# A change to a kernel

A Trainium2 kernel in raw Bass. Each change is traced through the code before it is run; then its result is given, and at the end why.

## The inputs

From the reference program:

~~~python
kernel_name = 'mk_sandwich_d1_jaxref_r4_75e187'
~~~

The reference program's inputs, by name, type and shape:

~~~text
L0_attn_hidden_states: float32 [8, 512, 1024]
L0_attn_Wq: float32 [1024, 1024]
L0_attn_Wk: float32 [1024, 1024]
L0_attn_Wv: float32 [1024, 1024]
L0_attn_Wo: float32 [1024, 1024]
L0_ffn_weight: float32 [1024, 1024]
L0_ffn_bias: float32 [1024]
L0_ffn_lora_A: float32 [3, 16, 1024]
L0_ffn_lora_B: float32 [3, 1024, 16]
L0_ffn_lora_start_indices: int32 [4]
~~~

## The kernel

This version passes the check below. Parts that the changes do not touch are left out, as marked.

~~~python
from contextlib import ExitStack
import concourse.bass as bass
from concourse import mybir
ALU = mybir.AluOpType
ACT = mybir.ActivationFunctionType
AX = mybir.AxisListType
F32 = mybir.dt.float32
F16 = mybir.dt.float16
I32 = mybir.dt.int32
ABSMAX = bass.bass_isa.ReduceOp.absmax
PART = 128
B, S, D = 8, 512, 1024
HEADS, HD = 16, 64
KT = D // PART
ST = S // PART
PAIRS = HEADS // 2
TILES = B * ST
NLORA, RANK, NSEG = 3, 16, 4
LR = NLORA * RANK
LOW_ROW = 64
CHUNKS, KC = 4, KT // 4
EPS = 1e-5
XS = 2.0 ** 10
XS2 = XS ** -2
V_DOWN = 2.0 ** -20
QK_DOWN = 2.0 ** -21
T_DOWN = 2.0 ** -20
ONE = 2.0 ** 14
P_LOG = 9.704060527839234
NEG = -1e30
LOWEST = -3e38
Q_ORDER = (3, 2, 0, 1)
S_OFF = {3: 0, 2: 512, 0: 896, 1: 1024}
S_LEN = 1280
BLOCKS = [(j, kt) for j in Q_ORDER for kt in range(j + 1)]
PT_GROUPS = ((0, 4), (4, 8), (8, 10))
BANK_Q, BANK_K, BANK_S, BANK_PT, BANK_O = 0, 1, 2, 5, 7
BANK_FF, BANK_AO, BANK_T, BANK_TR = 0, 2, 4, 5
C_ID = 0
C_MASK = C_ID + 128
C_COS = C_MASK + 512
C_SIN = C_COS + 512
C_BIASROW = C_SIN + 512
C_TB = C_BIASROW + 1
C_CODE = C_TB + TILES
C_HALF = C_CODE + 1
C_LEN = C_HALF + 4
W_V, W_Q, W_K, W_O, W_F = range(5)
def sandwich_kernel(nc, x, wq, wk, wv, wo, wf, bias, lora_a, lora_b, starts, consts, out):
# ... lines 50 to 54 left out
    attn = nc.dram_tensor("attn_scratch", (B * S, D), F32, kind="Internal").ap()
    attn_pairs = attn.rearrange("(b t p) (h c) -> b h p t c", b=B, p=PART, h=PAIRS)
    attn_tiles = attn.rearrange("(i p) d -> i p d", p=PART)
    with ExitStack() as ctx:
        def sb(name, shape, dt):
            return ctx.enter_context(nc.sbuf_tensor(name, shape, dt))
        def sem(name):
            return ctx.enter_context(nc.semaphore(name))
        region = [sb(f"region{i}", [PART, KT, 2, D], F16) for i in range(3)]
        w_dst = {W_V: region[2], W_Q: region[0], W_K: region[1], W_O: region[2], W_F: region[0]}
        arena1 = sb("arena1", [PART, 9216], F32)
# ... lines 66 to 70 left out
        w_raw = {W_V: raw1, W_Q: raw_r1, W_K: raw1, W_O: raw2, W_F: raw2}
        x_ring = arena2[:, 0:4096].rearrange("p (t d) -> p t d", t=ST)
        def half(ap, shape):
            return ap.bitcast(F16).rearrange(shape[0], **shape[1])
# ... lines 75 to 87 left out
        con = sb("con", [PART, C_LEN], F32)
# ... lines 89 to 100 left out
        w_part = sb("w_part", [PART, 5, CHUNKS], F32)
        w_pmax = sb("w_pmax", [PART, 8], F32)
        w_max = sb("w_max", [PART, 8], F32)
        expo_i = sb("expo_i", [PART, 8], I32)
        expo = sb("expo", [PART, 12], F32)
        field = sb("field", [PART, 2], F32)
        field_i = sb("field_i", [PART, 1], I32)
        pow2 = sb("pow2", [PART, 16], F32)
        S_SM, S_NEG, S_KAPPA, S_A, S_B, S_BIAS, S_KF, S_ROWS, S_NOTBIAS = range(5, 14)
# ... lines 110 to 116 left out
        y_out = r1f[:, 4096:6144].rearrange("p (a d) -> p a d", a=2)
        o_t = half(r1f[:, 6144:7168], ("p (k h t) -> p k h t", dict(k=KT, h=2)))
        xn2_t = half(r1f[:, 7168:8192], ("p (k h t) -> p k h t", dict(k=KT, h=2)))
        u1 = arena1[:, 0:1024]
        u2 = arena1[:, 1024:2048]
        xn2 = arena1[:, 2048:3072]
        b_raw = arena1[:, 3072:4096]
        b_split = half(arena1[:, 4096:5120], ("p (h n) -> p h n", dict(h=2)))
        a_raw = arena1[:, 5120:5120 + KT * LR].rearrange("p (k r) -> p k r", k=KT)
        a_split = half(arena1[:, 5504:5504 + KT * LR], ("p (k h r) -> p k h r", dict(k=KT, h=2)))
        t_f = arena1[0:LR, 5888:6016]
        t_stack = arena1[:, 6016:6080].bitcast(F16)
        ps = ctx.enter_context(nc.psum_tensor("ps", [PART, 8, 512], F32))
        ps_o = ps[:, BANK_O, :].rearrange("p (t c) -> p t c", t=ST)
        const_in = sem("const_in")
        raw_in = [[sem(f"raw_in_{w}_{c}") for c in range(CHUNKS)] for w in range(5)]
        x_in = [sem(f"x_in{t}") for t in range(ST)]
        lora_in = sem("lora_in")
        o_stored = [sem(f"o_stored{a}") for a in range(2)]
        part_max_done = sem("part_max_done")
        pmax_done = sem("pmax_done")
        max_done = sem("max_done")
        scale_done = sem("scale_done")
        w_high_done = sem("w_high_done")
        w_low_done = sem("w_low_done")
# ... lines 142 to 149 left out
        xt_low = sem("xt_low")
# ... lines 151 to 154 left out
        qk_high = sem("qk_high")
        qk_low = sem("qk_low")
        v_done = sem("v_done")
        v_high = sem("v_high")
        v_low = sem("v_low")
# ... lines 160 to 215 left out
        def need(eng, semaphore, count):
            if isinstance(count, int) and count <= 0:
                return
            eng.wait_ge(semaphore, count)
        def over_batches(eng, body):
            body(0, 0)
            with eng.Fori(0, (B - 2) // 2) as it:
                body(2 * it + 1, 1)
                body(2 * it + 2, 2)
            body(B - 1, B - 1)
        def over_tiles(eng, body):
            for i in range(4):
                body(i, i, i // 2)
            with eng.Fori(0, (TILES - 6) // 2) as it:
                body(2 * it + 4, 4, it + 2)
                body(2 * it + 5, 5, it + 2)
            for i in range(TILES - 2, TILES + 2):
                body(i, i, i // 2)
        block = ctx.enter_context(nc.Block())
        @block.sync
        def _(sp):
            sp.dma_start(con[:, :], consts).then_inc(const_in, 16)
            sp.dma_start(starts_i[:, :], starts).then_inc(const_in, 16)
            def load_raw(w, c):
                sp.dma_start(w_raw[w][:, KC * c:KC * (c + 1), :],
                             raw_dram[w][:, KC * c:KC * (c + 1), :]).then_inc(raw_in[w][c], 16)
            for t in range(ST):
                sp.dma_start(x_ring[:, t, :], x_v[0, t]).then_inc(x_in[t], 16)
            for w in (W_V, W_Q):
                for c in range(CHUNKS):
                    load_raw(w, c)
            for c in range(CHUNKS):
                sp.wait_ge(w_low_done, CHUNKS * W_V + c + 1)
                load_raw(W_K, c)
            def batch(b, kind):
                if kind < B - 1:
                    for t in range(ST):
                        sp.wait_ge(xt_done, 8 * b + 2 * t + 2)
                        sp.dma_start(x_ring[:, t, :], x_v[b + 1, t]).then_inc(x_in[t], 16)
                else:
                    sp.wait_ge(xt_done, 8 * B)
                    sp.wait_ge(qk_done, 2 * PAIRS * (B - 1))
                    sp.wait_ge(v_done, 8 * (B - 1))
                    for c in range(CHUNKS):
                        load_raw(W_O, c)
                if kind > 0:
                    sp.wait_ge(o_ready, 16 * b)
                    sp.dma_start(attn_pairs[b - 1, PAIRS - 1], o_pair[:, 1]).then_inc(o_stored[1], 16)
                for p in range(PAIRS - 1):
                    if kind == B - 1 and p == 5:
                        for c in range(CHUNKS):
                            sp.wait_ge(w_low_done, CHUNKS * W_O + c + 1)
                            load_raw(W_F, c)
                    sp.wait_ge(o_ready, 16 * b + 2 * p + 2)
                    sp.dma_start(attn_pairs[b, p], o_pair[:, p % 2]).then_inc(o_stored[p % 2], 16)
# ... lines 271 to 280 left out
            def load_tile(i, a):
                sp.dma_start(o_in[:, a], attn_tiles[i]).then_inc(o_tile_in[a], 16)
# ... lines 283 to 300 left out
        @block.tensor
        def _(pe):
            mm = nc.tensor.matmul
            def x_transposes(ring_t, hh, b_count):
                need(pe, xt_low, b_count)
                for k in range(4):
                    last = nc.tensor.transpose(ps[:, BANK_K, 128 * k:128 * k + 128],
                                               x_ring[:, ring_t, 512 * hh + 128 * k:512 * hh + 128 * k + 128],
                                               ident)
                last.then_inc(xt_done, 1)
            def qk_product(which, pair, par, ks):
                w, bank = region[which], (BANK_Q, BANK_K)[which]
                cols = slice(128 * pair, 128 * pair + 128)
                for k in ks:
                    o = ps[:, bank, :]
                    mm(o, w[:, k, 0, cols], xnt[par][:, k, 0, :], start=(k == 0), stop=False)
                    mm(o, w[:, k, 0, cols], xnt[par][:, k, 1, :], start=False, stop=False)
                    last = mm(o, w[:, k, 1, cols], xnt[par][:, k, 0, :], start=False, stop=(k == KT - 1))
                if ks[-1] == KT - 1:
                    last.then_inc(qk_done, 1)
            def v_product(t, h8, par, ks):
                cols = slice(512 * h8, 512 * h8 + 512)
                tok = slice(128 * t, 128 * t + 128)
                for k in ks:
                    o = ps[:, BANK_Q, :]
                    mm(o, xnt[par][:, k, 0, tok], region[2][:, k, 0, cols], start=(k == 0), stop=False)
                    mm(o, xnt[par][:, k, 0, tok], region[2][:, k, 1, cols], start=False, stop=False)
                    last = mm(o, xnt[par][:, k, 1, tok], region[2][:, k, 0, cols], start=False, stop=(k == KT - 1))
                if ks[-1] == KT - 1:
                    last.then_inc(v_done, 1)
            def pt_group(g, a):
                first, end = PT_GROUPS[g]
                for n in range(first, end):
                    j, kt = BLOCKS[n]
                    last = nc.tensor.transpose(ps[:, BANK_PT + g % 2, 128 * (n - first):128 * (n - first) + 128],
                                               scores[:, a, S_OFF[j] + 128 * kt:S_OFF[j] + 128 * kt + 128], ident)
                last.then_inc(pt_done, 1)
            def score_products(a, par):
                hrow = slice(64 * a, 64 * a + 64)
                for j in Q_ORDER:
                    n = 128 * (j + 1)
                    qs = slice(128 * j, 128 * j + 128)
                    flat = ps[:, BANK_S:BANK_S + 3, :].rearrange("p b n -> p (b n)")
                    o = flat[:, S_OFF[j]:S_OFF[j] + n]
                    mm(o, q_stack[:, par, a, qs], k_stack[:, par, a, 0:n], start=True, stop=False)
                    last = mm(o, q_stack[hrow, par, a, qs], k_low[hrow, par, 0:n], start=False, stop=True)
                    if j != 2:
                        last.then_inc(s_done, 1)
            def pv_products(head):
                for n, (j, kt) in enumerate(BLOCKS):
                    mm(ps_o[:, j, :], pt[:, 0, n, :], v_split[:, kt, head, :], start=(kt == 0), stop=False)
                    last = mm(ps_o[:, j, 0:HD], pt[:, 1, n, :], v_split[:, kt, head, 0:HD], start=False,
                              stop=(kt == j))
                last.then_inc(pv_done, 1)
            pe.wait_ge(const_in, 32)
            for t in range(ST):
                pe.wait_ge(xn_done, t + 1)
                for hh in range(2):
                    x_transposes(t, hh, 2 * t + hh)
            pe.wait_ge(xt_low, 8)
            for t in range(ST):
                if t == 0:
                    for c in range(CHUNKS):
                        pe.wait_ge(w_low_done, CHUNKS * W_V + c + 1)
                        v_product(0, 0, 0, range(KC * c, KC * (c + 1)))
                else:
                    pe.wait_ge(v_low, t)
                    v_product(t, 0, 0, range(KT))
            pe.wait_ge(v_low, ST)
            for which, w in ((0, W_Q), (1, W_K)):
                for c in range(CHUNKS):
                    pe.wait_ge(w_low_done, CHUNKS * w + c + 1)
                    qk_product(which, 0, 0, range(KC * c, KC * (c + 1)))
            def head_slot(b, kind, p, a):
                first, last_b = kind == 0, kind == B - 1
                bp = kind % 2
                g = 16 * b + 2 * p + a
# ... lines 378 to 392 left out
                def late_transposes():
                    if prev:
                        need(pe, pt_low, 3 * g - 2)
                        pt_group(2, 1 - a)
                def pv():
                    if prev:
                        head = (2 * p + a - 1) % HEADS
                        need(pe, pt_high, 3 * g)
                        need(pe, pt_low, 3 * g)
                        if 0 < 2 * p + a:
                            need(pe, v_low, 8 * b + (4 if head < 8 else 8))
                        need(pe, o_added, g - 1)
                        pv_products(head)
# ... lines 406 to 440 left out
            def batch(b, kind):
                for p in range(PAIRS):
                    for a in range(2):
                        head_slot(b, kind, p, a)
# ... lines 445 to 456 left out
            def tile_transposes(src, done):
                for hh in range(2):
                    for k in range(4):
                        last = nc.tensor.transpose(ps[:, BANK_TR + hh, 128 * k:128 * k + 128],
                                                   src[:, 512 * hh + 128 * k:512 * hh + 128 * k + 128], ident)
                    last.then_inc(done, 1)
            def product(act_t, w, bank, last_one):
                for k in range(KT):
                    for hl, wl in ((0, 0), (0, 1), (1, 0)):
                        for c in range(2):
                            final = last_one and k == KT - 1 and hl == 1
                            last = mm(ps[:, bank + c, :], act_t[:, k, hl, :], w[:, k, wl, 512 * c:512 * c + 512],
                                      start=(k == 0 and hl == 0 and wl == 0), stop=final)
                return last
# ... lines 471 to 515 left out
        def _(dve):
            v = nc.vector
            steps = [0]
            def chained(ins):
                steps[0] += 1
                ins.then_inc(dve_step, 1)
                dve.wait_ge(dve_step, steps[0])
            def part_max(w, c):
                dve.wait_ge(raw_in[w][c], 16)
                v.tensor_reduce(w_part[:, w, c:c + 1], w_raw[w][:, KC * c:KC * (c + 1), :], AX.XY, ALU.max,
                                apply_absolute_value=True).then_inc(part_max_done, 1)
            def join_max(w):
                dve.wait_ge(part_max_done, CHUNKS * (w + 1))
                v.tensor_reduce(w_pmax[:, w:w + 1], w_part[:, w, :], AX.X, ALU.max).then_inc(pmax_done, 1)
            def exponents(first, n):
                cols = slice(first, first + n)
                chained(v.tensor_scalar(expo_i[:, cols], w_max[:, cols].bitcast(I32), 23, None,
                                        ALU.logical_shift_right))
                chained(v.tensor_scalar(expo[:, cols], expo_i[:, cols], 30.0, None, ALU.max))
            def power(col, src, sign, plus):
                chained(v.tensor_scalar(field[:, 0:1], src, float(sign), float(plus), ALU.mult, ALU.add))
                chained(v.tensor_scalar(field_i[:, 0:1], field[:, 0:1], 1.0, 254.0, ALU.max, ALU.min))
                chained(v.tensor_scalar(pow2[:, col:col + 1].bitcast(I32), field_i[:, 0:1], 23, None,
                                        ALU.logical_shift_left))
            def weight_scale(w):
                dve.wait_ge(max_done, w + 1)
                exponents(w, 1)
                power(w, expo[:, w:w + 1], -1, 268)
                v.tensor_copy(pow2[:, 15:16], pow2[:, w:w + 1]).then_inc(scale_done, 1)
            def split_low(w, c):
                dve.wait_ge(w_high_done, CHUNKS * w + c + 1)
                ks = slice(KC * c, KC * (c + 1))
                v.scalar_tensor_tensor(w_dst[w][:, ks, 1, :], w_raw[w][:, ks, :], pow2[:, w:w + 1],
                                       w_dst[w][:, ks, 0, :], ALU.mult, ALU.subtract).then_inc(w_low_done, 1)
            def ln_stats(t, n):
                for c in range(2):
                    v.bn_stats(bn[:, t, c, :], x_ring[:, t, 512 * c:512 * c + 512]).then_inc(bn_done, 1)
                need(dve, bn_done, 2 * n + 2)
                v.nop(nofuse=True)
                v.bn_aggr(mean_var[:, t, :], bn[:, t, :, :].rearrange("p a b -> p (a b)")).then_inc(meanvar_done, 1)
                need(dve, meanvar_done, n + 1)
                v.tensor_scalar(var_s[:, t:t + 1], mean_var[:, t, 1:2], EPS, XS2, ALU.add,
                                ALU.mult).then_inc(var_done, 1)
            def ln_apply(t, n):
                need(dve, rstd_done, n + 1)
                v.tensor_scalar(x_ring[:, t, :], x_ring[:, t, :], mean_var[:, t, 0:1], rstd[:, t:t + 1],
                                ALU.subtract, ALU.mult).then_inc(xn_done, 1)
            def xt_evac(t, hh, par, n):
                need(dve, xt_high, n + 1)
                dst = xnt[par][:, 4 * hh:4 * hh + 4, :, 128 * t:128 * t + 128]
                v.tensor_tensor(dst[:, :, 1, :], ps[:, BANK_K, :].rearrange("p (k t) -> p k t", k=4),
                                dst[:, :, 0, :], ALU.subtract).then_inc(xt_low, 1)
            def v_evac(t, h8, n):
                need(dve, v_high, n + 1)
                dst = v_split[:, t, 8 * h8:8 * h8 + 8, :]
                v.scalar_tensor_tensor(dst[:, :, HD:2 * HD], ps[:, BANK_Q, :].rearrange("p (h c) -> p h c", h=8),
                                       V_DOWN, dst[:, :, 0:HD], ALU.mult, ALU.subtract).then_inc(v_low, 1)
            def qk_drain(which, n):
                bank = (BANK_Q, BANK_K)[which]
                need(dve, qk_done, n + 1)
                need(dve, qk_high, n)
                need(dve, qk_low, n)
                v.tensor_tensor(rotated[:, :], ps[:, bank, :], cos_t, ALU.mult)
                v.stream_shuffle(swapped[:, :], ps[:, bank, :], [r ^ 1 for r in range(32)]).then_inc(qk_drained, 1)
            def qk_low_parts(which, par, n):
                need(dve, rot_done, n + 1)
                need(dve, qk_high, n + 1)
                if which == 0:
                    v.tensor_tensor(q_stack[64:128, par, 0, :], rotated[0:64, :], q_stack[0:64, par, 0, :],
                                    ALU.subtract)
                    v.tensor_tensor(q_stack[0:64, par, 1, :], rotated[64:128, :], q_stack[64:128, par, 1, :],
                                    ALU.subtract).then_inc(qk_low, 1)
                else:
                    for a in range(2):
                        rows = slice(64 * a, 64 * a + 64)
                        last = v.tensor_tensor(k_low[rows, par, :], rotated[rows, :], k_stack[rows, par, a, :],
                                               ALU.subtract)
                    last.then_inc(qk_low, 1)
            def pt_evac(grp, h):
                first, end = PT_GROUPS[grp]
                need(dve, pt_high, 3 * h + grp + 1)
                src = ps[:, BANK_PT + grp % 2, 0:128 * (end - first)].rearrange("p (n q) -> p n q", q=PART)
                v.tensor_tensor(pt[:, 1, first:end, :], src, pt[:, 0, first:end, :], ALU.subtract).then_inc(pt_low, 1)
            dve.wait_ge(const_in, 32)
            for t in range(ST):
                dve.wait_ge(x_in[t], 16)
                ln_stats(t, t)
            for t in range(ST):
                ln_apply(t, t)
            for t in range(ST):
                for hh in range(2):
                    xt_evac(t, hh, 0, 2 * t + hh)
            chained(v.tensor_copy(starts_f[:, :], starts_i[:, :]))
            for n in range(NSEG):
                chained(v.tensor_scalar(le[:, n, :], con[0:LR, C_TB:C_TB + TILES], starts_f[:, n:n + 1], None,
# ... lines 611 to 616 left out
            chained(v.tensor_tensor(c3, c3, c2, ALU.mult))
            chained(v.tensor_tensor(c3, c3, c0, ALU.add))
            chained(v.tensor_scalar(adapter[:, :], c3, con[0:LR, C_CODE:C_CODE + 1], None, ALU.is_equal))
            for c in range(CHUNKS):
                part_max(W_V, c)
            join_max(W_V)
            weight_scale(W_V)
            for c in range(CHUNKS):
                split_low(W_V, c)
            for c in range(CHUNKS):
                part_max(W_Q, c)
            join_max(W_Q)
            v_evac(0, 0, 0)
            weight_scale(W_Q)
            for c in range(CHUNKS):
                split_low(W_Q, c)
                if c < 2:
                    v_evac(c + 1, 0, c + 1)
            for c in range(CHUNKS):
                part_max(W_K, c)
            join_max(W_K)
            v_evac(3, 0, 3)
            weight_scale(W_K)
            chained(v.tensor_tensor(expo[:, 8:9], expo[:, W_Q:W_Q + 1], expo[:, W_K:W_K + 1], ALU.add))
            power(S_SM, expo[:, 8:9], 1, -136)
            chained(v.tensor_scalar(pow2[:, S_NEG:S_NEG + 1], pow2[:, S_SM:S_SM + 1], -1.0, None, ALU.mult))
            for c in range(CHUNKS):
                split_low(W_K, c)
            qk_drain(0, 0)
            qk_low_parts(0, 0, 0)
            qk_drain(1, 1)
            qk_low_parts(1, 0, 1)
            def head_slot(b, kind, p, a):
                first, last_b = kind == 0, kind == B - 1
                g = 16 * b + 2 * p + a
# ... lines 652 to 661 left out
                if prev:
                    pt_evac(0, g - 1)
                    pt_evac(1, g - 1)
                for n, j in enumerate(Q_ORDER):
                    width = 128 * (j + 1)
                    flat = ps[:, BANK_S:BANK_S + 3, :].rearrange("p b n -> p (b n)")
                    cols = slice(S_OFF[j], S_OFF[j] + width)
# ... lines 669 to 673 left out
                    v.tensor_tensor_reduce(out=scores[:, a, cols], in0=flat[:, cols], in1=causal[:, 512 - width:512],
                                           scale=1.0, scalar=LOWEST, op0=ALU.add, op1=ALU.max,
                                           accum_out=row_max[:, a, j:j + 1]).then_inc(masked, 1)
                need(dve, masked, 4 * g + 4)
                v.tensor_scalar(exp_bias[:, a, :], row_max[:, a, :], pow2[:, S_NEG:S_NEG + 1], P_LOG, ALU.mult,
                                ALU.add).then_inc(bias_done, 1)
                if a == 1 and has_qk:
                    qk_drain(1, 2 * pr + 3)
                if prev:
                    pt_evac(2, g - 1)
                if a == 0 and has_qk:
                    qk_drain(0, 2 * pr + 2)
                if last_b and p in (1, 2):
                    part_max(W_O, 2 * (p - 1) + a)
# ... lines 688 to 698 left out
                if not last_b and p < 4:
                    if a == 0:
                        need(dve, x_in[p], 16 * (b + 2))
                        ln_stats(p, 4 * b + 4 + p)
                    else:
                        ln_apply(p, 4 * b + 4 + p)
                if prev:
                    h = g - 1
                    need(dve, exp_done, 4 * h + 4)
                    need(dve, o_ready, h)
                    v.reciprocal(row_inv[:, 1 - a, :], row_sum[:, 1 - a, :]).then_inc(inv_done, 1)
                    need(dve, o_copied, h + 1)
                    v.tensor_tensor(o_sum_t[:, :, :], ps_o[:, :, 0:HD], o_low[:, :, :], ALU.add).then_inc(o_added, 1)
                if has_qk:
                    qk_low_parts(a, (p + 1) % 2, 2 * pr + 2 + a)
                if a == 1 and not last_b and p < 4:
                    xt_evac(p, 0, 1 - bp, 8 * b + 8 + 2 * p)
            def batch(b, kind):
                for p in range(PAIRS):
                    for a in range(2):
                        head_slot(b, kind, p, a)
# ... lines 720 to 728 left out
            def low_of(grp, bank, dst, high_done, n, done):
                need(dve, high_done, n)
                ks = slice(4 * grp, 4 * grp + 4)
                v.tensor_tensor(dst[:, ks, 1, :], ps[:, bank, :].rearrange("p (k t) -> p k t", k=4),
                                dst[:, ks, 0, :], ALU.subtract).then_inc(done, 1)
            def stats(src, st, mv, bn_sem, mv_sem, n):
                for c in range(2):
                    v.bn_stats(st[:, c, :], src[c]).then_inc(bn_sem, 1)
                need(dve, bn_sem, 2 * n + 2)
                v.nop(nofuse=True)
                v.bn_aggr(mv[:, :], st[:, :, :].rearrange("p a b -> p (a b)")).then_inc(mv_sem, 1)
                need(dve, mv_sem, n + 1)
            def true_variance(sm, mv, unscale, done, n):
                v.tensor_scalar(sm[:, 3:4], mv[:, 1:2], unscale, unscale, ALU.mult, ALU.mult).then_inc(done, 1)
                need(dve, done, 2 * n + 1)
                v.tensor_scalar(sm[:, 0:1], sm[:, 3:4], EPS, None, ALU.add).then_inc(done, 1)
            def scale_and_shift(sm, mv, unscale, powered, done, n):
                need(dve, powered, n + 1)
                v.tensor_scalar(sm[:, 1:2], sm[:, 0:1], unscale, None, ALU.mult).then_inc(done, 1)
                need(dve, done, 2 * n + 1)
                v.tensor_scalar(sm[:, 2:3], mv[:, 0:1], sm[:, 1:2], -1.0, ALU.mult, ALU.mult).then_inc(done, 1)
# ... lines 750 to 798 left out
            def step(i, kind, i2):
# ... lines 800 to 830 left out
                if kind < TILES:
# ... lines 832 to 838 left out
                    v.tensor_scalar(xn2, x2[:, a], mvx[:, 0:1], smx[:, 1:2], ALU.subtract,
                                    ALU.mult).then_inc(xn2_done, 1)
            over_tiles(dve, step)
        @block.scalar
        def _(act):
            s = nc.scalar
            def split_high(w, c):
                act.wait_ge(scale_done, w + 1)
                act.wait_ge(raw_in[w][c], 16)
                ks = slice(KC * c, KC * (c + 1))
                s.activation(w_dst[w][:, ks, 0, :], w_raw[w][:, ks, :], ACT.Copy,
                             scale=pow2[:, w:w + 1]).then_inc(w_high_done, 1)
            def xt_evac(t, hh, par, n):
                need(act, xt_done, n + 1)
                dst = xnt[par][:, 4 * hh:4 * hh + 4, 0, 128 * t:128 * t + 128]
                s.activation(dst, ps[:, BANK_K, :].rearrange("p (k t) -> p k t", k=4),
                             ACT.Copy).then_inc(xt_high, 1)
            def v_evac(t, h8, n):
                need(act, v_done, n + 1)
                s.activation(v_split[:, t, 8 * h8:8 * h8 + 8, 0:HD],
                             ps[:, BANK_Q, :].rearrange("p (h c) -> p h c", h=8), ACT.Copy,
                             scale=V_DOWN).then_inc(v_high, 1)
            def qk_high_parts(which, par, n):
                need(act, rot_done, n + 1)
                dsts = [(0, q_stack[0:64, par, 0, :]), (1, q_stack[64:128, par, 1, :])] if which == 0 else [
                    (a, k_stack[64 * r:64 * r + 64, par, a, :]) for a in range(2) for r in range(2)]
                for a, dst in dsts:
                    last = s.activation(dst, rotated[64 * a:64 * a + 64, :], ACT.Copy)
                last.then_inc(qk_high, 1)
            def pt_evac(grp, h):
                first, end = PT_GROUPS[grp]
                need(act, pt_done, 3 * h + grp + 1)
                src = ps[:, BANK_PT + grp % 2, 0:128 * (end - first)].rearrange("p (n q) -> p n q", q=PART)
                s.activation(pt[:, 0, first:end, :], src, ACT.Copy).then_inc(pt_high, 1)
            def o_copy(h):
                need(act, pv_done, h + 1)
                need(act, o_added, h)
                s.activation(o_low[:, :, :], ps_o[:, :, HD:2 * HD], ACT.Copy).then_inc(o_copied, 1)
            for t in range(ST):
                for hh in range(2):
                    xt_evac(t, hh, 0, 2 * t + hh)
            for c in range(CHUNKS):
                split_high(W_V, c)
            v_evac(0, 0, 0)
            for c in range(CHUNKS):
                split_high(W_Q, c)
                if c < 2:
                    v_evac(c + 1, 0, c + 1)
            v_evac(3, 0, 3)
            for c in range(CHUNKS):
                if c == 0:
                    act.wait_ge(w_low_done, CHUNKS * (W_Q + 1))
                split_high(W_K, c)
            qk_high_parts(0, 0, 0)
            qk_high_parts(1, 0, 1)
            def head_slot(b, kind, p, a):
                first, last_b = kind == 0, kind == B - 1
                g = 16 * b + 2 * p + a
                pr = 8 * b + p
                prev = not (first and p == 0 and a == 0)
                bp = kind % 2
                if a == 0:
                    if not (first and p == 0) and not (last_b and p > 4):
                        q = (p - 1) % 8
                        v_evac(q % 4, 1 if q < 4 else 0, 3 + pr)
                    if not last_b and 1 <= p <= 4:
                        xt_evac(p - 1, 1, 1 - bp, 8 * b + 8 + 2 * p - 1)
                if prev:
                    for grp in range(3):
                        pt_evac(grp, g - 1)
                need(act, bias_done, g + 1)
                for j in Q_ORDER:
                    cols = slice(S_OFF[j], S_OFF[j] + 128 * (j + 1))
                    s.activation(scores[:, a, cols], scores[:, a, cols], ACT.Exp, bias=exp_bias[:, a, j:j + 1],
                                 scale=pow2[:, S_SM:S_SM + 1],
                                 accum_out=row_sum[:, a, j:j + 1]).then_inc(exp_done, 1)
                if last_b and p in (4, 5):
                    if p == 4 and a == 0:
                        act.wait_ge(v_done, 8 * B)
                    split_high(W_O, 2 * (p - 4) + a)
                if prev:
                    o_copy(g - 1)
                if not (last_b and p == PAIRS - 1):
                    qk_high_parts(a, (p + 1) % 2, 2 * pr + 2 + a)
                if a == 1 and not last_b and p < 4:
                    xt_evac(p, 0, 1 - bp, 8 * b + 8 + 2 * p)
            def batch(b, kind):
                for p in range(PAIRS):
                    for a in range(2):
                        head_slot(b, kind, p, a)
# ... lines 929 to 931 left out
            o_copy(HEADS * B - 1)
            def high_of(grp, bank, dst, made, n, done):
                need(act, made, n)
                s.activation(dst[:, 4 * grp:4 * grp + 4, 0, :], ps[:, bank, :].rearrange("p (k t) -> p k t", k=4),
                             ACT.Copy).then_inc(done, 1)
            def normalise(u, bank, sm, ready, n, done):
                need(act, ready, 2 * n + 2)
                s.activation(u.rearrange("p (c n) -> p c n", c=2), ps[:, bank:bank + 2, :], ACT.Identity,
                             bias=sm[:, 2:3], scale=sm[:, 1:2]).then_inc(done, 1)
# ... lines 941 to 963 left out
            def weight_max(w, n):
                pool.wait_ge(pmax_done, w + 1 + (1 if w == W_F else 0))
                gp.partition_all_reduce(w_max[:, w:w + n], w_pmax[:, w:w + n], PART, ABSMAX).then_inc(max_done, 1)
            def ln_rstd(t, n):
                need(pool, var_done, n + 1)
                gp.tensor_tensor(rstd[:, t:t + 1], var_s[:, t:t + 1], minus_half, ALU.pow).then_inc(rstd_done, 1)
            def rotate(n):
                need(pool, qk_drained, n + 1)
                gp.tensor_tensor(swapped[:, :], swapped[:, :], sin_t, ALU.mult).then_inc(rot_mul, 1)
                need(pool, rot_mul, n + 1)
                gp.tensor_tensor(rotated[:, :], rotated[:, :], swapped[:, :], ALU.add).then_inc(rot_done, 1)
            def o_scale(h, a, p, stored):
                need(pool, o_added, h + 1)
                need(pool, inv_done, h + 1)
                if a == 0:
                    need(pool, o_stored[p % 2], stored)
                gp.tensor_tensor(o_pair[:, p % 2, :, 64 * a:64 * a + 64], o_sum_t[:, :, :],
                                 row_inv[:, a, :].unsqueeze(2).broadcast_to([PART, ST, HD]),
                                 ALU.mult).then_inc(o_ready, 1)
# ... lines 983 to 989 left out
            def batch(b, kind):
                first, last_b = kind == 0, kind == B - 1
                for p in range(PAIRS):
                    for a in range(2):
                        g = 16 * b + 2 * p + a
                        pr = 8 * b + p
                        if last_b and p == 3 and a == 0:
                            weight_max(W_O, 1)
                        if a == 1 and not (last_b and p == PAIRS - 1):
                            rotate(2 * pr + 3)
                        if a == 0 and not (last_b and p == PAIRS - 1):
                            rotate(2 * pr + 2)
                        if not last_b and p < 4 and a == 0:
                            ln_rstd(p, 4 * b + 4 + p)
                        if not (first and p == 0 and a == 0):
                            if a == 1:
                                o_scale(g - 1, 0, p, 16 * (4 * b + p // 2))
                            else:
                                o_scale(g - 1, 1, p - 1, 0)
# ... lines 1009 to 1011 left out
            def power_half(sm, out_col, ready, n, done):
                need(pool, ready, n)
                gp.tensor_tensor(sm[:, out_col:out_col + 1], sm[:, 0:1], minus_half, ALU.pow).then_inc(done, 1)
            def step(i, kind, i2):
                if kind >= 2:
                    power_half(sm2, 0, var2_done, 2 * (i - 2) + 2, pow2_done)
                if kind < TILES:
                    power_half(sm1, 0, var1_done, 2 * i + 2, pow1_done)
                    power_half(smx, 1, varx_done, i + 1, powx_done)
# ... lines 1021 to 1036 left out
def kernel(**inputs):
# ... lines 1038 to 1058 left out
    args = [nc.dram_tensor(k, v.shape, _mybir.dt.from_np(v.dtype), kind="ExternalInput").ap()
            for k, v in arrays.items()]
    out = nc.dram_tensor("out", (B, S, D), F32, kind="ExternalOutput").ap()
# ... lines 1062 to 1065 left out
~~~

## The check

Each version is built for the chip and then run in the instruction-level simulator with its race detector on. The run must end, and the outputs must be finite and agree with the reference within bounds. A version can fail by a data race, a semaphore race, a deadlock, NaN or inf, wrong values, a read of memory that it has not written, or a refusal by the build. The simulator fills memory that was never written with NaN and refuses most reads of bytes that still belong to an earlier tile. The race detector takes semaphore waits and drains, with what follows from them, as order. Queue order serves between TensorE's matmuls and transposes, except in the row-tile case below; on another engine it does not order a compute instruction's write after an earlier compute instruction's read, whatever the distance. It also counts as data races, when nothing orders them, two engines on one PSUM bank and 32-partition quadrant, reads included; two matmuls from different row tiles of one tiling mode into one bank and quadrant; and two Pool instructions in which different Q7 cores both read or both write the same 16 partitions, the cores being counted from each operand's start partition. A wait on an engine's compute instruction covers its earlier compute instructions. Most reads of SBUF or PSUM bytes last written under another tensor's name are refused, padding included.

## Change 1, to the kernel above

~~~diff
--- before.py
+++ after.py
@@ -35,6 +35,8 @@
 BLOCKS = [(j, kt) for j in Q_ORDER for kt in range(j + 1)]
 PT_GROUPS = ((0, 4), (4, 8), (8, 10))
 BANK_Q, BANK_K, BANK_S, BANK_PT, BANK_O = 0, 1, 2, 5, 7
+FIRST_XT, FIRST_V = (1, 2, 3), (0, 2, 0, 7)
+BANK_SQUARES = 4
 BANK_FF, BANK_AO, BANK_T, BANK_TR = 0, 2, 4, 5
 C_ID = 0
 C_MASK = C_ID + 128
@@ -117,15 +119,15 @@
         y_out = r1f[:, 4096:6144].rearrange("p (a d) -> p a d", a=2)
         o_t = half(r1f[:, 6144:7168], ("p (k h t) -> p k h t", dict(k=KT, h=2)))
         xn2_t = half(r1f[:, 7168:8192], ("p (k h t) -> p k h t", dict(k=KT, h=2)))
-        u1 = arena1[:, 0:1024]
-        u2 = arena1[:, 1024:2048]
-        xn2 = arena1[:, 2048:3072]
-        b_raw = arena1[:, 3072:4096]
-        b_split = half(arena1[:, 4096:5120], ("p (h n) -> p h n", dict(h=2)))
-        a_raw = arena1[:, 5120:5120 + KT * LR].rearrange("p (k r) -> p k r", k=KT)
-        a_split = half(arena1[:, 5504:5504 + KT * LR], ("p (k h r) -> p k h r", dict(k=KT, h=2)))
-        t_f = arena1[0:LR, 5888:6016]
-        t_stack = arena1[:, 6016:6080].bitcast(F16)
+        b_raw = arena1[:, 0:1024]
+        b_split = half(arena1[:, 1024:2048], ("p (h n) -> p h n", dict(h=2)))
+        a_raw = arena1[:, 2048:2048 + KT * LR].rearrange("p (k r) -> p k r", k=KT)
+        a_split = half(arena1[:, 2432:2432 + KT * LR], ("p (k h r) -> p k h r", dict(k=KT, h=2)))
+        t_f = arena1[0:LR, 2816:2944]
+        t_stack = arena1[:, 2944:3008].bitcast(F16)
+        u1 = arena1[:, 4096:5120]
+        u2 = arena1[:, 5120:6144]
+        xn2 = arena1[:, 6144:7168]
         ps = ctx.enter_context(nc.psum_tensor("ps", [PART, 8, 512], F32))
         ps_o = ps[:, BANK_O, :].rearrange("p (t c) -> p t c", t=ST)
         const_in = sem("const_in")
@@ -134,6 +136,7 @@
         lora_in = sem("lora_in")
         o_stored = [sem(f"o_stored{a}") for a in range(2)]
         part_max_done = sem("part_max_done")
+        squares_done = sem("squares_done")
         pmax_done = sem("pmax_done")
         max_done = sem("max_done")
         scale_done = sem("scale_done")
@@ -234,13 +237,13 @@
         block = ctx.enter_context(nc.Block())
         @block.sync
         def _(sp):
-            sp.dma_start(con[:, :], consts).then_inc(const_in, 16)
-            sp.dma_start(starts_i[:, :], starts).then_inc(const_in, 16)
             def load_raw(w, c):
                 sp.dma_start(w_raw[w][:, KC * c:KC * (c + 1), :],
                              raw_dram[w][:, KC * c:KC * (c + 1), :]).then_inc(raw_in[w][c], 16)
             for t in range(ST):
                 sp.dma_start(x_ring[:, t, :], x_v[0, t]).then_inc(x_in[t], 16)
+            sp.dma_start(con[:, :], consts).then_inc(const_in, 16)
+            sp.dma_start(starts_i[:, :], starts).then_inc(const_in, 16)
             for w in (W_V, W_Q):
                 for c in range(CHUNKS):
                     load_raw(w, c)
@@ -301,10 +304,10 @@
         @block.tensor
         def _(pe):
             mm = nc.tensor.matmul
-            def x_transposes(ring_t, hh, b_count):
-                need(pe, xt_low, b_count)
+            def x_transposes(ring_t, hh, drained, bank=BANK_K):
+                need(pe, xt_low, drained)
                 for k in range(4):
-                    last = nc.tensor.transpose(ps[:, BANK_K, 128 * k:128 * k + 128],
+                    last = nc.tensor.transpose(ps[:, bank, 128 * k:128 * k + 128],
                                                x_ring[:, ring_t, 512 * hh + 128 * k:512 * hh + 128 * k + 128],
                                                ident)
                 last.then_inc(xt_done, 1)
@@ -318,11 +321,11 @@
                     last = mm(o, w[:, k, 1, cols], xnt[par][:, k, 0, :], start=False, stop=(k == KT - 1))
                 if ks[-1] == KT - 1:
                     last.then_inc(qk_done, 1)
-            def v_product(t, h8, par, ks):
+            def v_product(t, h8, par, ks, bank=BANK_Q):
                 cols = slice(512 * h8, 512 * h8 + 512)
                 tok = slice(128 * t, 128 * t + 128)
                 for k in ks:
-                    o = ps[:, BANK_Q, :]
+                    o = ps[:, bank, :]
                     mm(o, xnt[par][:, k, 0, tok], region[2][:, k, 0, cols], start=(k == 0), stop=False)
                     mm(o, xnt[par][:, k, 0, tok], region[2][:, k, 1, cols], start=False, stop=False)
                     last = mm(o, xnt[par][:, k, 1, tok], region[2][:, k, 0, cols], start=False, stop=(k == KT - 1))
@@ -356,21 +359,22 @@
             for t in range(ST):
                 pe.wait_ge(xn_done, t + 1)
                 for hh in range(2):
-                    x_transposes(t, hh, 2 * t + hh)
+                    n = 2 * t + hh
+                    x_transposes(t, hh, n - 2, FIRST_XT[n % 3])
             pe.wait_ge(xt_low, 8)
-            for t in range(ST):
-                if t == 0:
-                    for c in range(CHUNKS):
-                        pe.wait_ge(w_low_done, CHUNKS * W_V + c + 1)
-                        v_product(0, 0, 0, range(KC * c, KC * (c + 1)))
-                else:
-                    pe.wait_ge(v_low, t)
-                    v_product(t, 0, 0, range(KT))
-            pe.wait_ge(v_low, ST)
+            for c in range(CHUNKS):
+                pe.wait_ge(w_low_done, CHUNKS * W_V + c + 1)
+                v_product(0, 0, 0, range(KC * c, KC * (c + 1)), FIRST_V[0])
+            v_product(1, 0, 0, range(KT), FIRST_V[1])
+            pe.wait_ge(v_low, 1)
+            v_product(2, 0, 0, range(KT), FIRST_V[2])
             for which, w in ((0, W_Q), (1, W_K)):
+                if which == 0:
+                    pe.wait_ge(v_low, 3)
                 for c in range(CHUNKS):
                     pe.wait_ge(w_low_done, CHUNKS * w + c + 1)
                     qk_product(which, 0, 0, range(KC * c, KC * (c + 1)))
+            v_product(3, 0, 0, range(KT), FIRST_V[3])
             def head_slot(b, kind, p, a):
                 first, last_b = kind == 0, kind == B - 1
                 bp = kind % 2
@@ -525,7 +529,10 @@
                 v.tensor_reduce(w_part[:, w, c:c + 1], w_raw[w][:, KC * c:KC * (c + 1), :], AX.XY, ALU.max,
                                 apply_absolute_value=True).then_inc(part_max_done, 1)
             def join_max(w):
-                dve.wait_ge(part_max_done, CHUNKS * (w + 1))
+                if w in (W_Q, W_K):
+                    dve.wait_ge(squares_done, CHUNKS * w)
+                else:
+                    dve.wait_ge(part_max_done, CHUNKS * {W_V: 1, W_O: 2, W_F: 3}[w])
                 v.tensor_reduce(w_pmax[:, w:w + 1], w_part[:, w, :], AX.X, ALU.max).then_inc(pmax_done, 1)
             def exponents(first, n):
                 cols = slice(first, first + n)
@@ -539,7 +546,15 @@
                                         ALU.logical_shift_left))
             def weight_scale(w):
                 dve.wait_ge(max_done, w + 1)
-                exponents(w, 1)
+                if w in (W_Q, W_K):
+                    chained(v.tensor_scalar(expo_i[:, w:w + 1], w_max[:, w:w + 1].bitcast(I32), 23, None,
+                                            ALU.logical_shift_right))
+                    chained(v.tensor_scalar(expo_i[:, w:w + 1], expo_i[:, w:w + 1], 127.0, None, ALU.add))
+                    chained(v.tensor_scalar(expo_i[:, w:w + 1], expo_i[:, w:w + 1], 1, None,
+                                            ALU.logical_shift_right))
+                    chained(v.tensor_copy(expo[:, w:w + 1], expo_i[:, w:w + 1]))
+                else:
+                    exponents(w, 1)
                 power(w, expo[:, w:w + 1], -1, 268)
                 v.tensor_copy(pow2[:, 15:16], pow2[:, w:w + 1]).then_inc(scale_done, 1)
             def split_low(w, c):
@@ -560,15 +575,15 @@
                 need(dve, rstd_done, n + 1)
                 v.tensor_scalar(x_ring[:, t, :], x_ring[:, t, :], mean_var[:, t, 0:1], rstd[:, t:t + 1],
                                 ALU.subtract, ALU.mult).then_inc(xn_done, 1)
-            def xt_evac(t, hh, par, n):
+            def xt_evac(t, hh, par, n, bank=BANK_K):
                 need(dve, xt_high, n + 1)
                 dst = xnt[par][:, 4 * hh:4 * hh + 4, :, 128 * t:128 * t + 128]
-                v.tensor_tensor(dst[:, :, 1, :], ps[:, BANK_K, :].rearrange("p (k t) -> p k t", k=4),
+                v.tensor_tensor(dst[:, :, 1, :], ps[:, bank, :].rearrange("p (k t) -> p k t", k=4),
                                 dst[:, :, 0, :], ALU.subtract).then_inc(xt_low, 1)
-            def v_evac(t, h8, n):
+            def v_evac(t, h8, n, bank=BANK_Q):
                 need(dve, v_high, n + 1)
                 dst = v_split[:, t, 8 * h8:8 * h8 + 8, :]
-                v.scalar_tensor_tensor(dst[:, :, HD:2 * HD], ps[:, BANK_Q, :].rearrange("p (h c) -> p h c", h=8),
+                v.scalar_tensor_tensor(dst[:, :, HD:2 * HD], ps[:, bank, :].rearrange("p (h c) -> p h c", h=8),
                                        V_DOWN, dst[:, :, 0:HD], ALU.mult, ALU.subtract).then_inc(v_low, 1)
             def qk_drain(which, n):
                 bank = (BANK_Q, BANK_K)[which]
@@ -602,9 +617,36 @@
                 ln_stats(t, t)
             for t in range(ST):
                 ln_apply(t, t)
-            for t in range(ST):
-                for hh in range(2):
-                    xt_evac(t, hh, 0, 2 * t + hh)
+            for n in range(2 * ST):
+                xt_evac(n // 2, n % 2, 0, n, FIRST_XT[n % 3])
+                if n % 2 == 1:
+                    part_max(W_V, n // 2)
+            join_max(W_V)
+            weight_scale(W_V)
+            for c in range(CHUNKS):
+                split_low(W_V, c)
+            v_evac(0, 0, 0, FIRST_V[0])
+            join_max(W_Q)
+            weight_scale(W_Q)
+            split_low(W_Q, 0)
+            v_evac(1, 0, 1, FIRST_V[1])
+            for c in range(1, CHUNKS):
+                split_low(W_Q, c)
+            v_evac(2, 0, 2, FIRST_V[2])
+            join_max(W_K)
+            weight_scale(W_K)
+            chained(v.tensor_tensor(expo[:, 8:9], expo[:, W_Q:W_Q + 1], expo[:, W_K:W_K + 1], ALU.add))
+            power(S_SM, expo[:, 8:9], 1, -136)
+            chained(v.tensor_scalar(pow2[:, S_NEG:S_NEG + 1], pow2[:, S_SM:S_SM + 1], -1.0, None, ALU.mult))
+            split_low(W_K, 0)
+            split_low(W_K, 1)
+            qk_drain(0, 0)
+            split_low(W_K, 2)
+            split_low(W_K, 3)
+            qk_low_parts(0, 0, 0)
+            qk_drain(1, 1)
+            qk_low_parts(1, 0, 1)
+            v_evac(3, 0, 3, FIRST_V[3])
             chained(v.tensor_copy(starts_f[:, :], starts_i[:, :]))
             for n in range(NSEG):
                 chained(v.tensor_scalar(le[:, n, :], con[0:LR, C_TB:C_TB + TILES], starts_f[:, n:n + 1], None,
@@ -617,35 +659,6 @@
             chained(v.tensor_tensor(c3, c3, c2, ALU.mult))
             chained(v.tensor_tensor(c3, c3, c0, ALU.add))
             chained(v.tensor_scalar(adapter[:, :], c3, con[0:LR, C_CODE:C_CODE + 1], None, ALU.is_equal))
-            for c in range(CHUNKS):
-                part_max(W_V, c)
-            join_max(W_V)
-            weight_scale(W_V)
-            for c in range(CHUNKS):
-                split_low(W_V, c)
-            for c in range(CHUNKS):
-                part_max(W_Q, c)
-            join_max(W_Q)
-            v_evac(0, 0, 0)
-            weight_scale(W_Q)
-            for c in range(CHUNKS):
-                split_low(W_Q, c)
-                if c < 2:
-                    v_evac(c + 1, 0, c + 1)
-            for c in range(CHUNKS):
-                part_max(W_K, c)
-            join_max(W_K)
-            v_evac(3, 0, 3)
-            weight_scale(W_K)
-            chained(v.tensor_tensor(expo[:, 8:9], expo[:, W_Q:W_Q + 1], expo[:, W_K:W_K + 1], ALU.add))
-            power(S_SM, expo[:, 8:9], 1, -136)
-            chained(v.tensor_scalar(pow2[:, S_NEG:S_NEG + 1], pow2[:, S_SM:S_SM + 1], -1.0, None, ALU.mult))
-            for c in range(CHUNKS):
-                split_low(W_K, c)
-            qk_drain(0, 0)
-            qk_low_parts(0, 0, 0)
-            qk_drain(1, 1)
-            qk_low_parts(1, 0, 1)
             def head_slot(b, kind, p, a):
                 first, last_b = kind == 0, kind == B - 1
                 g = 16 * b + 2 * p + a
@@ -662,6 +675,10 @@
                 if prev:
                     pt_evac(0, g - 1)
                     pt_evac(1, g - 1)
+                def late_evacs():
+                    qk_low_parts(a, (p + 1) % 2, 2 * pr + 2 + a)
+                    if a == 1 and not last_b and p < 4:
+                        xt_evac(p, 0, 1 - bp, 8 * b + 8 + 2 * p)
                 for n, j in enumerate(Q_ORDER):
                     width = 128 * (j + 1)
                     flat = ps[:, BANK_S:BANK_S + 3, :].rearrange("p b n -> p (b n)")
@@ -681,6 +698,8 @@
                     qk_drain(1, 2 * pr + 3)
                 if prev:
                     pt_evac(2, g - 1)
+                if a == 1 and has_qk:
+                    late_evacs()
                 if a == 0 and has_qk:
                     qk_drain(0, 2 * pr + 2)
                 if last_b and p in (1, 2):
@@ -700,8 +719,6 @@
                     if a == 0:
                         need(dve, x_in[p], 16 * (b + 2))
                         ln_stats(p, 4 * b + 4 + p)
-                    else:
-                        ln_apply(p, 4 * b + 4 + p)
                 if prev:
                     h = g - 1
                     need(dve, exp_done, 4 * h + 4)
@@ -709,10 +726,10 @@
                     v.reciprocal(row_inv[:, 1 - a, :], row_sum[:, 1 - a, :]).then_inc(inv_done, 1)
                     need(dve, o_copied, h + 1)
                     v.tensor_tensor(o_sum_t[:, :, :], ps_o[:, :, 0:HD], o_low[:, :, :], ALU.add).then_inc(o_added, 1)
-                if has_qk:
-                    qk_low_parts(a, (p + 1) % 2, 2 * pr + 2 + a)
-                if a == 1 and not last_b and p < 4:
-                    xt_evac(p, 0, 1 - bp, 8 * b + 8 + 2 * p)
+                if a == 0 and has_qk:
+                    late_evacs()
+                if a == 0 and not last_b and p < 4:
+                    ln_apply(p, 4 * b + 4 + p)
             def batch(b, kind):
                 for p in range(PAIRS):
                     for a in range(2):
@@ -848,15 +865,15 @@
                 ks = slice(KC * c, KC * (c + 1))
                 s.activation(w_dst[w][:, ks, 0, :], w_raw[w][:, ks, :], ACT.Copy,
                              scale=pow2[:, w:w + 1]).then_inc(w_high_done, 1)
-            def xt_evac(t, hh, par, n):
+            def xt_evac(t, hh, par, n, bank=BANK_K):
                 need(act, xt_done, n + 1)
                 dst = xnt[par][:, 4 * hh:4 * hh + 4, 0, 128 * t:128 * t + 128]
-                s.activation(dst, ps[:, BANK_K, :].rearrange("p (k t) -> p k t", k=4),
+                s.activation(dst, ps[:, bank, :].rearrange("p (k t) -> p k t", k=4),
                              ACT.Copy).then_inc(xt_high, 1)
-            def v_evac(t, h8, n):
+            def v_evac(t, h8, n, bank=BANK_Q):
                 need(act, v_done, n + 1)
                 s.activation(v_split[:, t, 8 * h8:8 * h8 + 8, 0:HD],
-                             ps[:, BANK_Q, :].rearrange("p (h c) -> p h c", h=8), ACT.Copy,
+                             ps[:, bank, :].rearrange("p (h c) -> p h c", h=8), ACT.Copy,
                              scale=V_DOWN).then_inc(v_high, 1)
             def qk_high_parts(which, par, n):
                 need(act, rot_done, n + 1)
@@ -874,23 +891,35 @@
                 need(act, pv_done, h + 1)
                 need(act, o_added, h)
                 s.activation(o_low[:, :, :], ps_o[:, :, HD:2 * HD], ACT.Copy).then_inc(o_copied, 1)
-            for t in range(ST):
-                for hh in range(2):
-                    xt_evac(t, hh, 0, 2 * t + hh)
+            def squares(w, c):
+                act.wait_ge(raw_in[w][c], 16)
+                if (w, c) != (W_Q, 0):
+                    act.wait_ge(squares_done, CHUNKS * (w - W_Q) + c)
+                s.activation(ps[:, BANK_SQUARES:BANK_SQUARES + 4, :].rearrange("p b n -> p (b n)"),
+                             w_raw[w][:, KC * c:KC * (c + 1), :].rearrange("p k n -> p (k n)"), ACT.Square,
+                             accum_out=w_part[:, w, c:c + 1]).then_inc(squares_done, 1)
+            for n in range(2 * ST):
+                xt_evac(n // 2, n % 2, 0, n, FIRST_XT[n % 3])
             for c in range(CHUNKS):
                 split_high(W_V, c)
-            v_evac(0, 0, 0)
+            squares(W_Q, 0)
+            squares(W_Q, 1)
+            v_evac(0, 0, 0, FIRST_V[0])
+            squares(W_Q, 2)
+            squares(W_Q, 3)
+            split_high(W_Q, 0)
+            v_evac(1, 0, 1, FIRST_V[1])
+            for c in range(1, CHUNKS):
+                split_high(W_Q, c)
+            v_evac(2, 0, 2, FIRST_V[2])
             for c in range(CHUNKS):
-                split_high(W_Q, c)
-                if c < 2:
-                    v_evac(c + 1, 0, c + 1)
-            v_evac(3, 0, 3)
+                squares(W_K, c)
+            act.wait_ge(w_low_done, CHUNKS * (W_Q + 1))
             for c in range(CHUNKS):
-                if c == 0:
-                    act.wait_ge(w_low_done, CHUNKS * (W_Q + 1))
                 split_high(W_K, c)
             qk_high_parts(0, 0, 0)
             qk_high_parts(1, 0, 1)
+            v_evac(3, 0, 3, FIRST_V[3])
             def head_slot(b, kind, p, a):
                 first, last_b = kind == 0, kind == B - 1
                 g = 16 * b + 2 * p + a
@@ -916,12 +945,14 @@
                     if p == 4 and a == 0:
                         act.wait_ge(v_done, 8 * B)
                     split_high(W_O, 2 * (p - 4) + a)
-                if prev:
+                if prev and a == 0:
                     o_copy(g - 1)
                 if not (last_b and p == PAIRS - 1):
                     qk_high_parts(a, (p + 1) % 2, 2 * pr + 2 + a)
                 if a == 1 and not last_b and p < 4:
                     xt_evac(p, 0, 1 - bp, 8 * b + 8 + 2 * p)
+                if a == 1:
+                    o_copy(g - 1)
             def batch(b, kind):
                 for p in range(PAIRS):
                     for a in range(2):
~~~

### Trace

1. Hunks in order.
 - Constants: `FIRST_XT`, `FIRST_V`, `BANK_SQUARES = 4`.
 - arena1 tail views: LoRA views move to 0:3008, `u1`/`u2`/`xn2` to 4096:7168.
 - `squares_done` is new.
 - SP: the two constant DMAs follow the x DMAs.
 - PE: bank arguments, new prologue order, `v_product(3)` last in bank 7.
 - DVE: `join_max` waits, exponent path for W_Q/W_K, bank arguments, prologue reordered, adapter chain later, `late_evacs`, `ln_apply` moved to a == 0.
 - ACT: bank arguments, `squares`, prologue reordered, `o_copy` last when a == 1.

2. First transposes. n = 0..7 takes banks 1,2,3,1,2,3,1,2. n = 3 reuses bank 1 under `need(pe, xt_low, drained)` with drained = 1, which is evacuation 0. DVE's evacuation 0 itself waited `xt_high` 1, so ACT's read is over too. n = 7 (bank 2) needs 5, which is evacuation 4. ACT on bank n+1 and DVE on bank n never share a bank. Closed.

3. First v products. Product 0 uses bank 0, last used by nobody. Product 1 uses bank 2, whose last reader is evacuation 7, and `pe.wait_ge(xt_low, 8)` precedes. Product 2 returns to bank 0 after `v_low` 1. `qk_product(0)` in bank 0 waits `v_low` 3, and bank 1 for K was drained at `xt_low` 8. Product 1 has no own weight wait, but the loop before it reached `w_low_done` 4.

4. Product 3 in bank 7, which is `BANK_O`. Does pv reach it too early? The first pv is at g = 1, with p = 0, a = 1: `0 < 2*p + a` holds, so `need(pe, v_low, 4)`. The fourth `v_low` is DVE's evacuation of that bank, itself behind `v_high` 4. Ordered.

5. `squares` writes 2048 fp32, four banks 4..7, from a 2 x 1024 raw chunk. By the Trainium skill's PSUM page ScalarE may write PSUM in a 4-byte dtype, so the operand is legal. Can PE be in those banks? Until the K product, PE is in 0..3. `v_product(3)` in bank 7 follows `w_low_done` 12, which needs `w_high_done` 12, issued by ACT after all eight squares; a wait on an engine's compute instruction covers its earlier compute instructions. Scores in bank 4 and transposes in 5, 6 come after the same point on PE. No collision.

6. Successive squares overwrite the same banks. The waits are 1,2,3 for W_Q and 4,5,6,7 for W_K. DVE `join_max` waits 4 and 8, and `part_max_done` 4, 8, 12 for V, O, F, four per part_max set. `w_part` columns are written by ACT for Q and K before the read. `pmax_done` still rises once per weight, so Pool's counts hold.

7. Values. w_max is now the largest sum of squares S = m 2^(E-127). The new field is (E + 127) >> 1, which is the biased exponent of sqrt(S), and sqrt(S) is at least the largest weight. Scaled by 2^(141-e) every weight stays under 2^15, inside fp16. For roughly normal weights sqrt(S) is about 45 sigma, so high parts sit three or four bits lower than before; the low half still holds the residual well above the subnormals. `power(S_SM, ..., 1, -136)` uses the same `expo` columns, so the logit scale follows. The int steps are small, exact in fp32, and each is `chained`, in-place ones too. The dropped floor of 30 matters only for nearly zero weights.

8. Raw buffers. `load_raw(W_K)` into raw1 waits `w_low_done` c+1. The readers of W_V's raw chunk are part_max, split_high and split_low: all behind that count. ACT's `squares(W_Q)` reads `raw_r1`, and split_high(W_K) still waits `w_low_done` 8.

9. Prologue for a cycle. ACT squares Q 0..1, v_evac 0 (v_done 1 after w_low 4), squares 2..3; DVE join_max(W_Q) at 4, scale_done 2; ACT split_high(W_Q,0), v_evac(1); DVE split_low(W_Q,0), v_evac(1); ACT splits 1..3, v_evac(2) with v_done 3 after v_low 1. DVE v_evac(2) gives v_low 3, PE starts Q. DVE `join_max(W_K)` meets squares_done 8. `qk_drain(0, 0)` sits between split_low(W_K,1) and (W_K,2); it needs qk_done 1, which asks only w_low 8 and v_low 3. Then w_low 12, K product, `qk_drain(1, 1)`, ACT v_evac(3), DVE v_evac(3). It runs through.

10. The moved drain has a second side. `rotated`/`swapped` are written, and ACT may write `q_stack` after rot_done 1, before split_low(W_K,2..3) has read raw1. Formerly all four splits came first. If those views lie in raw1 chunks 2 or 3, this is a race, against ACT's own split_high reads as well. Their placement is in lines left out. If they lie in chunks 0 and 1, the ACT reads precede the drain through `w_high_done` 10, but split_low 0 and 1 precede it only in DVE's queue, and the wait for qk_done 1 does not cover them, so that would be a race too. `qk_low_parts(0,0,0)` stays after split_low 3 on DVE. Not decidable from printed lines.

11. Tail views. Within themselves they do not overlap: a_split ends at 2816, t_f at 2944, t_stack at 3008, then 4096 to 7168. Who last used arena1[0:3008] before the LoRA DMA, and what SP waits for, is left out; the names' writers are unchanged.

12. Main slot, a == 1. DVE: qk_drain(1), pt_evac(2), then `late_evacs`. qk_low_parts needs rot_done 2pr+4 (Pool's rotate is first in its slot) and qk_high, which ACT issues after Exp, already fed by bias_done. Its xt_evac needs xt_high, ACT before the moved o_copy, and xt_done from PE, fed by xn_done from a == 0. PE's pv in this slot asks pt_low 3g, given before late_evacs, and `o_added` g-1, given a slot earlier. Hence DVE's own o_added g is not in the loop. ACT's o_copy then needs pv_done g; DVE's sum waits for it. No printed cycle; PE's exact place for the transposes is left out.

13. `ln_apply` at the end of a == 0: needs rstd_done 4b+5+p. Pool's ln_rstd follows rotate(2pr+2) in that slot, ahead of o_scale, and DVE's qk_drain(0) and ln_stats come first. It rewrites x_ring[p] after the bn reads, ordered through var_done and rstd_done. k_low at parity (p+1)%2, now written earlier, was last read by pair p-1's scores, behind s_done.

14. Constants after x: DVE and PE still wait `const_in` 32. The adapter chain moved late, and its consumers are in the tail.

15. Weighing: no printed line gives a certain fault. The riskiest new access is the four-bank square output, closed by `w_low_done` 12 through `w_high_done` ahead of bank 7 and the scores. What remains possible is a race through the hidden arena1 placement (steps 10, 11). The forecast is a pass, with a data race the likeliest alternative.

Verdict before the run: it passes the check (chance of passing: 64 in 100).

### Result

The version passed the check.

## Why change 1 passed

A near version failed with a data race:

~~~text
PsumBankConflict: PSUM bank conflict (core 0): PE WRITE(ps) and the earlier Activation READ(ps) both use PSUM bank 2, partitions 0-31, and nothing orders them: the earlier instruction is Activation instruction #38 and engine PE is only synchronized with Activation instructions through #37.
Prior Instruction I-12021 : ACT Activation wait:S[v_done]>=4 out=[dt.float16@v_split_set+6144:[[8192, 128], [128, 8], [1, 64]]] in=[dt.float32@ps_set+1024:[[4096, 128], [1, 512]], 0, 0.00000095367431640625, 0] func=ActivationFunctionType.Copy  update:S[v_high]++1
[cut]
~~~

From that version to this one:

~~~diff
--- before.py
+++ after.py
@@ -36,5 +36,5 @@
 PT_GROUPS = ((0, 4), (4, 8), (8, 10))
 BANK_Q, BANK_K, BANK_S, BANK_PT, BANK_O = 0, 1, 2, 5, 7
-FIRST_XT, FIRST_V = (1, 2, 3), (0, 2)
+FIRST_XT, FIRST_V = (1, 2, 3), (0, 2, 0, 7)
 BANK_SQUARES = 4
 BANK_FF, BANK_AO, BANK_T, BANK_TR = 0, 2, 4, 5
@@ -368,5 +368,5 @@
             v_product(1, 0, 0, range(KT), FIRST_V[1])
             pe.wait_ge(v_low, 1)
-            v_product(2, 0, 0, range(KT), FIRST_V[0])
+            v_product(2, 0, 0, range(KT), FIRST_V[2])
             for which, w in ((0, W_Q), (1, W_K)):
                 if which == 0:
@@ -375,5 +375,5 @@
                     pe.wait_ge(w_low_done, CHUNKS * w + c + 1)
                     qk_product(which, 0, 0, range(KC * c, KC * (c + 1)))
-            v_product(3, 0, 0, range(KT), FIRST_V[1])
+            v_product(3, 0, 0, range(KT), FIRST_V[3])
             def head_slot(b, kind, p, a):
                 first, last_b = kind == 0, kind == B - 1
@@ -633,5 +633,5 @@
             for c in range(1, CHUNKS):
                 split_low(W_Q, c)
-            v_evac(2, 0, 2, FIRST_V[0])
+            v_evac(2, 0, 2, FIRST_V[2])
             join_max(W_K)
             weight_scale(W_K)
@@ -647,5 +647,5 @@
             qk_drain(1, 1)
             qk_low_parts(1, 0, 1)
-            v_evac(3, 0, 3, FIRST_V[1])
+            v_evac(3, 0, 3, FIRST_V[3])
             chained(v.tensor_copy(starts_f[:, :], starts_i[:, :]))
             for n in range(NSEG):
@@ -912,5 +912,5 @@
             for c in range(1, CHUNKS):
                 split_high(W_Q, c)
-            v_evac(2, 0, 2, FIRST_V[0])
+            v_evac(2, 0, 2, FIRST_V[2])
             for c in range(CHUNKS):
                 squares(W_K, c)
@@ -920,5 +920,5 @@
             qk_high_parts(0, 0, 0)
             qk_high_parts(1, 0, 1)
-            v_evac(3, 0, 3, FIRST_V[1])
+            v_evac(3, 0, 3, FIRST_V[3])
             def head_slot(b, kind, p, a):
                 first, last_b = kind == 0, kind == B - 1
~~~

The weakest spot is the fourth first-batch V product. PE now issues `v_product(3, 0, 0, range(KT), FIRST_V[3])` after the K product and does not wait for its evacuation before the first head slot. ACT and then DVE read its bank late, after `qk_high_parts(1, 0, 1)` and `qk_low_parts(1, 0, 1)`.

`FIRST_V[3]` is 7, which is `BANK_O`. The first `pv_products` comes at g = 1 with head 0, and there `need(pe, v_low, 8*b + (4 if head < 8 else 8))` asks for `v_low` 4, which DVE signals after ACT's `v_high` 4.

In the near version `FIRST_V[1]` put that product in bank 2. The message's reader waits `v_done` >= 4, so it is `v_evac(3, ...)`. Counting ACT's prologue gives 37 instructions through the last copy of `qk_high_parts(1, 0, 1)` and 38 for this evacuation, as the message says. The PE writer's line is cut; likely it is the first score product, since `BANK_S` is 2 and `S_OFF[3]` is 0.

The deciding rule, that two engines on one PSUM bank and quadrant need an order, is in the check, the message and the skill's PSUM page. Product 2 stays in bank 0 in both versions.

On a chip. No chip run of this version is shown, and a pass in the simulator leaves that open.

The trace in hindsight. The forecast was right. Step 4 decided it: bank 7 is rewritten first by pv at g = 1, behind `v_low` 4.

The last sentence of step 7 is wrong by the printed code: `(E + 127) >> 1` is at least 63, so the dropped floor of 30 could never take effect, even for zero weights.

Step 10 left open where the rotation views lie against `raw1`, and step 11 left open who last used the part of arena1 that the moved LoRA views take and what SP waits for. Those lines are left out; the pass shows that the simulator met no race or foreign read there. Step 12 left PE's exact place for the late transposes open, and the run ended without deadlock. Step 14's remark about the adapter's consumers also rested on left-out lines. Step 15 ranked the square output as the riskiest access, while the near version broke at the bank given to product 3, the subject of step 4; in this version both are closed by printed lines.

To carry over. When a prologue product is moved so late that its evacuation is no longer waited for before the main loop, find the first main-loop write to its PSUM bank and check that this write waits on the evacuation's last reader.
